# A change to a kernel

A Trainium2 kernel in raw Bass for eight cores. Each change is traced through the code before it is run; then its result is given, and at the end why.

## The inputs

From the reference program:

~~~python
kernel_name = 'mk_recurrent_d1_jaxref_r8_26de62'
~~~

The reference program's inputs, by name, type and shape, before any split over the cores:

~~~text
L0_attn_hidden_states: float32 [2, 1024, 512]
L0_attn_up_w: float32 [128, 512]
L0_attn_gate_w: float32 [128, 512]
L0_attn_local_point: float32 [128]
L0_attn_local_approx_output: float32 [512, 128]
L0_attn_fuse_weight: float32 [512, 128, 6]
L0_attn_discount_factor: float32 [6]
L0_attn_ffn_gate_w: float32 [1248, 512]
L0_attn_ffn_up_w: float32 [1248, 512]
L0_attn_ffn_down_w: float32 [512, 1248]
L0_ffn_gate_t: int32 [1792, 512]
L0_ffn_up_t: int32 [1792, 512]
L0_ffn_down_t: int32 [512, 1792]
L0_ffn_gate_s: float32 [1792]
L0_ffn_up_s: float32 [1792]
L0_ffn_down_s: float32 [512]
~~~

## The kernel

This version passes the check below.

~~~python
import math
from contextlib import ExitStack
import concourse.bass as bass
from concourse import mybir
P = 128
F32 = mybir.dt.float32
F32R = mybir.dt.float32r
F16 = mybir.dt.float16
I32 = mybir.dt.int32
ALU = mybir.AluOpType
ACT = mybir.ActivationFunctionType
CORES = 8
ALL_ROWS = 2048
ROWS = ALL_ROWS // CORES
RT = ROWS // P
H = 512
KT = H // P
S = 128
G = 6
FA, FB = 1792, 1248
JA = FA // P
JB = (FB + P - 1) // P
CW = KT * P
CHUNK = 3 * CW
GATE, UP, DOWN = PARTS = tuple(slice(i * CW, (i + 1) * CW) for i in range(3))
ORDER = "BBABABAABAABABAABAABAAAB"
UNITS = len(ORDER)
NTH = [ORDER[:u].count(ORDER[u]) for u in range(UNITS)]
UNIT_A = [u for u in range(UNITS) if ORDER[u] == "A"]
UNIT_B = [u for u in range(UNITS) if ORDER[u] == "B"]
assert len(UNIT_A) == JA and len(UNIT_B) == JB
RAW = 6
INTS = 4
WD = 4
WB = 4
HB = 3
WARM = 20
SPLIT = 2
TERM_AFTER = {u: n // 2 for n, u in enumerate(UNIT_A) if n % 2 == 0}
FUSE_AFTER = {u: n // 2 for n, u in enumerate(UNIT_A) if n % 2 == 1}
XS = 2.0 ** 11
HALF = H // 2
EPS = 1e-5
KEEP = 2.5
RESULTS = ((0, slice(0, H)), (1, slice(0, HALF)), (1, slice(HALF, H)))
GSC, USC, LP, DISC = 0, JA, 2 * JA, 2 * JA + 1
VEC = 2 * JA + 1 + G
def build(nc, x, wA, wB, wlocal, wfuse, vec, dscale, out):
    with ExitStack() as ctx:
        def sb(name, shape, dt):
            return ctx.enter_context(nc.sbuf_tensor(name, shape, dt))
        def psum(name):
            return ctx.enter_context(nc.psum_tensor(name, [P, 512], F32))
        def sem(name):
            return ctx.enter_context(nc.semaphore(name))
        xrow = sb("xrow", [P, RT, H], F32)
        xn = sb("xn", [P, RT, H], F32)
        res = xn
        xhi = sb("xhi", [P, KT, ROWS], F32R)
        xlo = sb("xlo", [P, KT, ROWS], F32R)
        xhi16 = sb("xhi16", [P, KT, ROWS], F16)
        xlo16 = sb("xlo16", [P, KT, ROWS], F16)
        bn = sb("bn", [P, RT, 6], F32)
        mv = sb("mv", [P, RT, 2], F32)
        negm = sb("negm", [P, 1], F32)
        rstd = sb("rstd", [P, RT], F32)
        eps = sb("eps", [P, 1], F32)
        unused = sb("unused", [P, 2], F32)
        ident = sb("ident", [P, P], F32)
        idle = sb("idle", [P, ROWS], F16)
        raw = sb("raw", [P, RAW, CHUNK], F32)
        wint = sb("wint", [P, INTS, 2 * CW], F16)
        wdown = sb("wdown", [P, WD, CW], F32R)
        whi = sb("whi", [P, WB, CHUNK], F32R)
        wlo = sb("wlo", [P, WB, CHUNK], F32R)
        lraw = sb("lraw", [P, 2 * CW], F32)
        lhi = sb("lhi", [P, 2 * CW], F32R)
        llo = sb("llo", [P, 2 * CW], F32R)
        fraw = sb("fraw", [P, G + 1, H], F32)
        fhi = sb("fhi", [P, G + 1, H], F32R)
        flo = sb("flo", [P, G + 1, H], F32R)
        vecs = sb("vecs", [P, VEC], F32)
        em = sb("em", [P, G], F32)
        euler = sb("euler", [P, G], F32)
        minus = sb("minus", [P, G], F32)
        dsb = sb("dsb", [P, H], F32)
        sg = sb("sg", [P, 2, ROWS], F32)
        h32 = sb("h32", [P, 2, ROWS], F32)
        hhi = sb("hhi", [P, HB, ROWS], F32R)
        hlo = sb("hlo", [P, HB, ROWS], F32R)
        up = sb("up", [P, 2, ROWS], F32)
        delta = sb("delta", [P, ROWS], F32)
        near = sb("near", [P, ROWS], F32)
        thi = sb("thi", [P, G + 1, ROWS], F32R)
        tlo = sb("tlo", [P, G + 1, ROWS], F32R)
        g = lraw[:, :].rearrange("p (i h) -> p i h", i=RT)
        late = sb("late", [P, HALF], F32)
        pair = [(psum(f"gate{i}"), psum(f"up{i}")) for i in range(2)]
        acc_a = [psum(f"acc_a{i}") for i in range(RT)]
        acc_b = [psum(f"acc_b{i}") for i in range(RT)]
        last_bank = pair[1][0]
        s_x = [sem(f"s_x{i}") for i in range(RT)]
        s_vec = sem("s_vec")
        s_ds = sem("s_ds")
        s_local = [sem(f"s_local{i}") for i in range(2)]
        s_fuse = [sem(f"s_fuse{m}") for m in range(G + 1)]
        s_part = [[sem(f"s_part{u}_{p}") for p in range(3)] for u in range(SPLIT)]
        s_raw = [sem(f"s_raw{i}") for i in range(RAW)]
        s_out = [sem(f"s_out{i}") for i in range(RT + 1)]
        s_eps = sem("s_eps")
        s_idle = sem("s_idle")
        s_xhi16 = sem("s_xhi16")
        s_xlo16 = sem("s_xlo16")
        s_scales = sem("s_scales")
        s_zero = sem("s_zero")
        s_id = sem("s_id")
        s_bn = sem("s_bn")
        s_ag = sem("s_ag")
        s_sd = sem("s_sd")
        s_neg = sem("s_neg")
        s_rs = sem("s_rs")
        s_xn = [sem(f"s_xn{i}") for i in range(RT)]
        s_T = sem("s_T")
        s_xhi = sem("s_xhi")
        s_xlo = sem("s_xlo")
        s_lhi = sem("s_lhi")
        s_llo = sem("s_llo")
        s_em = sem("s_em")
        s_pow = sem("s_pow")
        s_fhi = sem("s_fhi")
        s_flo = sem("s_flo")
        s_int = sem("s_int")
        s_wdown = sem("s_wdown")
        s_whi = sem("s_whi")
        s_wlo = sem("s_wlo")
        s_gate = sem("s_gate")
        s_up = sem("s_up")
        s_silu = sem("s_silu")
        s_free = sem("s_free")
        s_hhi = sem("s_hhi")
        s_hlo = sem("s_hlo")
        s_down = sem("s_down")
        s_dve = sem("s_dve")
        s_term = sem("s_term")
        s_ascaled = sem("s_ascaled")
        s_g = sem("s_g")
        s_s = sem("s_s")
        s_res = sem("s_res")
        block = ctx.enter_context(nc.Block())
        def banks(u):
            return pair[(u + 1) % 2]
        def landed(u, part):
            if u < SPLIT:
                return s_part[u][part], 16
            return s_raw[u % RAW], 16 * (u // RAW + (u % RAW >= SPLIT))
        def turned(i):
            return acc_b[i][:, :].rearrange("p (k r) -> p k r", k=KT)
        @block.sync
        def _(sp):
            def source(u):
                n = NTH[u]
                return (wA if ORDER[u] == "A" else wB)[:, n * CHUNK:(n + 1) * CHUNK]
            def target(u):
                to = raw[:, u % RAW, :]
                return to.bitcast(I32) if ORDER[u] == "A" else to
            for i in range(RT):
                sp.dma_start(xrow[:, i, :], x[i * P:(i + 1) * P, :]).then_inc(s_x[i], 16)
            for n in range(2):
                part = slice((1 - n) * CW, (2 - n) * CW)
                sp.dma_start(lraw[:, part], wlocal[:, part]).then_inc(s_local[n], 16)
            for u in range(SPLIT):
                for p, part in enumerate(PARTS):
                    sp.dma_start(target(u)[:, part], source(u)[:, part]).then_inc(s_part[u][p], 16)
            for u in range(SPLIT, UNITS):
                before = u - RAW
                if before >= 0:
                    if ORDER[before] == "A":
                        sp.wait_ge(s_int, NTH[before] + 1)
                        sp.wait_ge(s_wdown, NTH[before] + 1)
                    else:
                        sp.wait_ge(s_wlo, 3 * NTH[before] + 3)
                sp.dma_start(target(u), source(u)).then_inc(s_raw[u % RAW], 16)
                if u in FUSE_AFTER:
                    m = FUSE_AFTER[u]
                    sp.dma_start(fraw[:, m, :], wfuse[:, m * H:(m + 1) * H]).then_inc(s_fuse[m], 16)
            sp.dma_start(dsb[:, :], dscale).then_inc(s_ds, 16)
            for n, (i, cols) in enumerate(RESULTS):
                sp.wait_ge(s_res, n + 1)
                sp.dma_start(out[i * P:(i + 1) * P, cols], res[:, i, cols]).then_inc(s_out[n], 16)
            for n in range(len(RESULTS)):
                sp.wait_ge(s_out[n], 16)
        @block.gpsimd
        def _(pool):
            pool.memset(ident[:, :], 0.0).then_inc(s_zero, 1)
            pool.wait_ge(s_zero, 1)
            pool.affine_select(out=ident[:, :], in_=ident[:, :], compare_op=ALU.not_equal, fill=1.0, base=0,
                               pattern=[[-1, P]], channel_multiplier=1).then_inc(s_id, 1)
            pool.memset(euler[:, :], math.e).then_inc(s_pow, 1)
            pool.wait_ge(s_neg, 1)
            pool.wait_ge(s_rs, 1)
            pool.tensor_scalar(xn[:, 0, :], xrow[:, 0, :], negm[:, 0:1], rstd[:, 0:1], ALU.add, ALU.mult)\
                .then_inc(s_xn[0], 1)
            for n in range(2):
                part = slice((1 - n) * CW, (2 - n) * CW)
                pool.wait_ge(s_local[n], 16)
                pool.tensor_scalar(lhi[:, part], lraw[:, part], 1.0, 1.0, ALU.mult, ALU.mult).then_inc(s_lhi, 1)
            pool.wait_ge(s_vec, 16)
            pool.tensor_scalar(minus[:, :], vecs[:, DISC:DISC + G], -1.0, 1.0, ALU.mult, ALU.mult).then_inc(s_pow, 1)
            pool.wait_ge(s_pow, 2)
            pool.tensor_tensor(minus[:, 1:G], minus[:, 1:G], vecs[:, DISC:DISC + G - 1], ALU.add).then_inc(s_pow, 1)
            pool.wait_ge(s_pow, 3)
            pool.tensor_tensor(em[:, :], euler[:, :], minus[:, :], ALU.pow).then_inc(s_em, 1)
        @block.scalar
        def _(act):
            def integers_down(u):
                a = NTH[u]
                act.wait_ge(*landed(u, 2))
                if a >= WD:
                    act.wait_ge(s_down, UNIT_A[a - WD] + 1)
                act.activation(wdown[:, a % WD, :], raw[:, u % RAW, DOWN].bitcast(I32), ACT.Copy).then_inc(s_wdown, 1)
            def weights_high(u, p):
                b = NTH[u]
                act.wait_ge(*landed(u, p))
                if b >= WB and p == 0:
                    act.wait_ge(s_down, UNIT_B[b - WB] + 1)
                act.activation(whi[:, b % WB, PARTS[p]], raw[:, u % RAW, PARTS[p]], ACT.Copy).then_inc(s_whi, 1)
            def fuse_high(m):
                act.wait_ge(s_fuse[m], 16)
                act.activation(fhi[:, m, :], fraw[:, m, :], ACT.Copy).then_inc(s_fhi, 1)
            act.dma_start(vecs[:, :], vec).then_inc(s_vec, 16)
            act.wait_ge(s_eps, 1)
            act.activation(unused[:, 0:1], eps[:, :], ACT.Sqrt)
            for i in range(RT):
                act.wait_ge(s_ag, i + 1)
                act.activation(rstd[:, i:i + 1], mv[:, i, 1:2], ACT.Sqrt, bias=eps[:, 0:1]).then_inc(s_sd, 1)
                if i == 0:
                    act.activation(negm[:, :], mv[:, 0, 0:1], ACT.Copy, scale=-1.0).then_inc(s_neg, 1)
            for i in range(RT):
                act.wait_ge(s_T, i + 1)
                act.activation(xhi[:, :, i * P:(i + 1) * P], turned(i), ACT.Copy).then_inc(s_xhi, 1)
            act.activation(unused[:, 1:2], eps[:, :], ACT.Silu)
            weights_high(0, 0)
            weights_high(0, 1)
            for i in range(RT):
                act.wait_ge(s_xlo, i + 1)
                act.activation(xhi16[:, :, i * P:(i + 1) * P], turned(i), ACT.Copy, scale=XS).then_inc(s_xhi16, 1)
            weights_high(0, 2)
            for p in range(3):
                weights_high(1, p)
            act.wait_ge(s_scales, 2)
            for u in range(UNITS):
                coming = ORDER[u + 2] if u + 2 < UNITS else None
                act.wait_ge(s_gate, u + 2)
                act.activation(sg[:, u % 2, :], banks(u)[0][:, 0:ROWS], ACT.Silu,
                               scale=vecs[:, GSC + NTH[u]:GSC + NTH[u] + 1] if ORDER[u] == "A" else 1.0).then_inc(s_silu, 1)
                if coming == "B":
                    weights_high(u + 2, 0)
                act.wait_ge(s_free, u + 2)
                if u >= HB:
                    act.wait_ge(s_down, u - HB + 1)
                act.activation(hhi[:, u % HB, :], h32[:, u % 2, :], ACT.Copy).then_inc(s_hhi, 1)
                if coming == "A":
                    integers_down(u + 2)
                if coming == "B":
                    weights_high(u + 2, 1)
                    weights_high(u + 2, 2)
                if u in FUSE_AFTER:
                    fuse_high(FUSE_AFTER[u])
            for i in range(RT):
                act.wait_ge(s_ascaled, i + 1)
                act.activation(g[:, i, :], g[:, i, :], ACT.Silu).then_inc(s_g, 1)
        @block.vector
        def _(dve):
            steps = [0]
            def link(ins):
                steps[0] += 1
                ins.then_inc(s_dve, 1)
                dve.wait_ge(s_dve, steps[0])
            def stats(i):
                dve.wait_ge(s_x[i], 16)
                dve.bn_stats(bn[:, i, :], xrow[:, i, :]).then_inc(s_bn, 1)
            def aggregate(i):
                dve.wait_ge(s_bn, i + 1)
                dve.bn_aggr(mv[:, i, :], bn[:, i, :]).then_inc(s_ag, 1)
            def inverse(i):
                dve.wait_ge(s_sd, i + 1)
                dve.reciprocal(rstd[:, i:i + 1], rstd[:, i:i + 1]).then_inc(s_rs, 1)
            def local_low(n):
                part = slice((1 - n) * CW, (2 - n) * CW)
                dve.wait_ge(s_lhi, n + 1)
                dve.tensor_tensor(llo[:, part], lraw[:, part], lhi[:, part].bitcast(F32), ALU.subtract).then_inc(s_llo, 1)
            def weights_low(u, p):
                b, part = NTH[u], PARTS[p]
                if b >= WB and p == 0:
                    dve.wait_ge(s_down, UNIT_B[b - WB] + 1)
                dve.wait_ge(s_whi, 3 * b + p + 1)
                dve.tensor_tensor(wlo[:, b % WB, part], raw[:, u % RAW, part], whi[:, b % WB, part].bitcast(F32),
                                  ALU.subtract).then_inc(s_wlo, 1)
            def integers(u):
                a = NTH[u]
                dve.wait_ge(*landed(u, 1))
                if a >= INTS:
                    dve.wait_ge(s_up, UNIT_A[a - INTS] + 2)
                dve.tensor_scalar(wint[:, a % INTS, :], raw[:, u % RAW, 0:2 * CW].bitcast(I32), 1.0, None, ALU.mult)\
                    .then_inc(s_int, 1)
            def fuse_low(m):
                dve.wait_ge(s_fhi, m + 1)
                dve.tensor_tensor(flo[:, m, :], fraw[:, m, :], fhi[:, m, :].bitcast(F32), ALU.subtract).then_inc(s_flo, 1)
            def local_out():
                distance, projection = banks(-1)
                dve.wait_ge(s_gate, 1)
                dve.tensor_scalar(delta[:, :], distance[:, 0:ROWS], vecs[:, LP:LP + 1], None, ALU.subtract).then_inc(s_dve, 1)
                dve.wait_ge(s_up, 1)
                dve.tensor_scalar(up[:, 0, :], projection[:, 0:ROWS], 1.0, None, ALU.mult).then_inc(s_free, 1)
                steps[0] += 1
                dve.wait_ge(s_dve, steps[0])
                link(dve.scalar_tensor_tensor(out=near[:, :], in0=delta[:, :], scalar=KEEP, in1=delta[:, :],
                                              op0=ALU.is_le, op1=ALU.mult))
                link(dve.scalar_tensor_tensor(out=near[:, :], in0=delta[:, :], scalar=-KEEP, in1=near[:, :],
                                              op0=ALU.is_ge, op1=ALU.mult))
                dve.wait_ge(s_free, 1)
            def term(m):
                old, new = up[:, (m + 1) % 2, :], up[:, m % 2, :]
                if m:
                    if m == 1:
                        dve.wait_ge(s_em, 1)
                    link(dve.scalar_tensor_tensor(out=new, in0=old, scalar=em[:, m - 1:m], in1=(near if m == 5 else delta)[:, :],
                                                  op0=ALU.mult, op1=ALU.mult))
                link(dve.tensor_scalar(thi[:, m, :], new, 1.0, None, ALU.mult))
                dve.tensor_tensor(tlo[:, m, :], new, thi[:, m, :].bitcast(F32), ALU.subtract).then_inc(s_term, 1)
            dve.memset(idle[:, :], 0.0).then_inc(s_idle, 1)
            dve.memset(eps[:, :], EPS).then_inc(s_eps, 1)
            stats(0)
            aggregate(0)
            stats(1)
            inverse(0)
            aggregate(1)
            inverse(1)
            dve.wait_ge(s_rs, 2)
            dve.tensor_scalar(xn[:, 1, :], xrow[:, 1, :], mv[:, 1, 0:1], rstd[:, 1:2], ALU.subtract, ALU.mult)\
                .then_inc(s_xn[1], 1)
            for i in range(RT):
                rows = slice(i * P, (i + 1) * P)
                dve.wait_ge(s_xhi, i + 1)
                dve.tensor_tensor(xlo[:, :, rows], turned(i), xhi[:, :, rows].bitcast(F32), ALU.subtract).then_inc(s_xlo, 1)
            local_low(0)
            local_low(1)
            weights_low(0, 0)
            weights_low(0, 1)
            dve.wait_ge(s_vec, 16)
            for scales in (slice(GSC, GSC + JA), slice(USC, USC + JA)):
                dve.tensor_scalar(vecs[:, scales], vecs[:, scales], 1.0 / XS, None, ALU.mult).then_inc(s_scales, 1)
            local_out()
            for i in range(RT):
                rows = slice(i * P, (i + 1) * P)
                dve.wait_ge(s_xhi16, i + 1)
                dve.scalar_tensor_tensor(out=xlo16[:, :, rows], in0=turned(i), scalar=XS, in1=xhi16[:, :, rows],
                                         op0=ALU.mult, op1=ALU.subtract).then_inc(s_xlo16, 1)
            weights_low(0, 2)
            for p in range(3):
                weights_low(1, p)
            dve.wait_ge(s_scales, 2)
            for u in range(UNITS):
                coming = ORDER[u + 2] if u + 2 < UNITS else None
                dve.wait_ge(s_up, u + 2)
                dve.wait_ge(s_silu, u + 1)
                dve.scalar_tensor_tensor(out=h32[:, u % 2, :], in0=banks(u)[1][:, 0:ROWS],
                                         scalar=vecs[:, USC + NTH[u]:USC + NTH[u] + 1] if ORDER[u] == "A" else 1.0,
                                         in1=sg[:, u % 2, :], op0=ALU.mult, op1=ALU.mult).then_inc(s_free, 1)
                if coming == "A":
                    integers(u + 2)
                if coming == "B":
                    weights_low(u + 2, 0)
                dve.wait_ge(s_hhi, u + 1)
                dve.tensor_tensor(hlo[:, u % HB, :], h32[:, u % 2, :], hhi[:, u % HB, :].bitcast(F32), ALU.subtract)\
                    .then_inc(s_hlo, 1)
                if coming == "B":
                    weights_low(u + 2, 1)
                    weights_low(u + 2, 2)
                if u in TERM_AFTER:
                    term(TERM_AFTER[u])
                if u in FUSE_AFTER:
                    fuse_low(FUSE_AFTER[u])
            dve.wait_ge(s_ds, 16)
            dve.wait_ge(s_down, UNIT_A[-1] + 1)
            for i in range(RT):
                dve.tensor_tensor(g[:, i, :], acc_a[i][:, :], dsb[:, :], ALU.mult).then_inc(s_ascaled, 1)
            def scaled(dst, part, i, cols):
                link(dve.tensor_tensor(dst, part, g[:, i, cols], ALU.mult))
            dve.wait_ge(s_g, RT)
            for n, (i, cols) in enumerate(RESULTS):
                if n < 2:
                    dve.wait_ge(s_s, n + 1)
                scaled(res[:, i, cols], acc_b[i][:, cols], i, cols)
                whole = dve.tensor_tensor(res[:, i, cols], res[:, i, cols], xrow[:, i, cols], ALU.add)
                if n < 2:
                    whole.then_inc(s_res, 1)
                else:
                    link(whole)
                    dve.wait_ge(s_s, n + 1)
                    scaled(late[:, :], last_bank[:, 0:HALF], i, cols)
                    dve.tensor_tensor(res[:, i, cols], res[:, i, cols], late[:, :], ALU.add).then_inc(s_res, 1)
        @block.tensor
        def _(pe):
            def keep_warm(n):
                for _ in range(n):
                    pe.matmul(pair[1][0][:, 0:ROWS], idle[:, 0:P], idle[:, :], start=True, stop=True)
            def times(bank, w, rows, first=False, final=False):
                for k in range(KT):
                    ins = pe.matmul(bank[:, 0:ROWS], w[:, k * P:(k + 1) * P], rows[:, k, :],
                                    start=(first and k == 0), stop=(final and k == KT - 1))
                return ins
            def local():
                distance, projection = banks(-1)
                far, near_by = slice(CW, 2 * CW), slice(0, CW)
                pe.wait_ge(s_xhi, RT)
                pe.wait_ge(s_lhi, 1)
                times(distance, lhi[:, far], xhi, first=True)
                pe.wait_ge(s_lhi, 2)
                times(projection, lhi[:, near_by], xhi, first=True)
                pe.wait_ge(s_llo, 1)
                times(distance, llo[:, far], xhi)
                pe.wait_ge(s_xlo, RT)
                times(distance, lhi[:, far], xlo, final=True).then_inc(s_gate, 1)
                times(projection, lhi[:, near_by], xlo)
                pe.wait_ge(s_llo, 2)
                times(projection, llo[:, near_by], xhi, final=True).then_inc(s_up, 1)
            def gate_up(u):
                n = NTH[u]
                if u >= 1:
                    pe.wait_ge(s_free, u)
                gate, up_bank = banks(u)
                if ORDER[u] == "A":
                    w = wint[:, n % INTS, :]
                    pe.wait_ge(s_int, n + 1)
                    if n == 0:
                        pe.wait_ge(s_xlo16, RT)
                    times(gate, w[:, GATE], xhi16, first=True)
                    times(gate, w[:, GATE], xlo16, final=True).then_inc(s_gate, 1)
                    times(up_bank, w[:, UP], xhi16, first=True)
                    times(up_bank, w[:, UP], xlo16, final=True).then_inc(s_up, 1)
                else:
                    hi, lo = whi[:, n % WB, :], wlo[:, n % WB, :]
                    pe.wait_ge(s_wlo, 3 * n + 1)
                    times(gate, hi[:, GATE], xhi, first=True)
                    times(gate, hi[:, GATE], xlo)
                    times(gate, lo[:, GATE], xhi, final=True).then_inc(s_gate, 1)
                    pe.wait_ge(s_wlo, 3 * n + 2)
                    times(up_bank, hi[:, UP], xhi, first=True)
                    times(up_bank, hi[:, UP], xlo)
                    times(up_bank, lo[:, UP], xhi, final=True).then_inc(s_up, 1)
            def down_passes(u):
                n = NTH[u]
                if ORDER[u] == "A":
                    wd = wdown[:, n % WD, :]
                    return [(hhi, wd), (hlo, wd)]
                wd = whi[:, n % WB, DOWN]
                return [(hhi, wd), (hlo, wd), (hhi, wlo[:, n % WB, DOWN])]
            def down(u):
                n = NTH[u]
                pe.wait_ge(s_hlo, u + 1)
                if ORDER[u] == "A":
                    pe.wait_ge(s_wdown, n + 1)
                    acc, last = acc_a, n == JA - 1
                else:
                    pe.wait_ge(s_wlo, 3 * n + 3)
                    if n == 0:
                        pe.wait_ge(s_xlo16, RT)
                    acc, last = acc_b, False
                passes = down_passes(u)
                for i in range(RT):
                    for p, (h, w) in enumerate(passes):
                        ins = pe.matmul(acc[i][:, :], h[:, u % HB, i * P:(i + 1) * P], w,
                                        start=(n == 0 and p == 0), stop=(last and p == len(passes) - 1))
                ins.then_inc(s_down, 1)
            def taylor_and_last_down(bank, i, cols, start):
                rows, u = slice(i * P, (i + 1) * P), UNITS - 1
                for m in range(G + 1):
                    for p, (a, w) in enumerate(((thi, fhi), (tlo, fhi), (thi, flo))):
                        pe.matmul(bank, a[:, m, rows], w[:, m, cols], start=(start and m == 0 and p == 0), stop=False)
                pe.wait_ge(s_hlo, UNITS)
                passes = down_passes(u)
                for p, (h, w) in enumerate(passes):
                    ins = pe.matmul(bank, h[:, u % HB, rows], w[:, cols], start=False, stop=(p == len(passes) - 1))
                ins.then_inc(s_s, 1)
            pe.wait_ge(s_idle, 1)
            keep_warm(WARM)
            pe.wait_ge(s_id, 1)
            for i in range(RT):
                pe.wait_ge(s_xn[i], 1)
                for k in range(KT):
                    ins = pe.transpose(acc_b[i][:, k * P:(k + 1) * P], xn[:, i, k * P:(k + 1) * P], ident[:, :])
                ins.then_inc(s_T, 1)
            local()
            for u in range(UNITS):
                gate_up(u)
                if u >= 2:
                    down(u - 2)
            down(UNITS - 2)
            pe.wait_ge(s_wlo, 3 * JB)
            pe.wait_ge(s_term, G + 1)
            pe.wait_ge(s_flo, G + 1)
            for n, (i, cols) in enumerate(RESULTS):
                if n == 2:
                    pe.wait_ge(s_free, UNITS)
                taylor_and_last_down(last_bank[:, 0:HALF] if n == 2 else acc_b[i][:, cols], i, cols, n == 2)
def kernel(**inputs):
    import numpy as np
    import concourse.bacc as bacc
    from concourse.bass_utils import run_bass_kernel_spmd as run
    def pad_tiles(w, tiles):
        return np.concatenate([w, np.zeros((tiles * P - w.shape[0], w.shape[1]), w.dtype)])
    def first(w, tiles):
        return pad_tiles(w, tiles).reshape(tiles, P, KT, P).transpose(3, 0, 2, 1).reshape(P, tiles, CW)
    def second(w, tiles):
        return pad_tiles(w.T, tiles).reshape(tiles, P, H).transpose(1, 0, 2)
    def chunks(gate, up, down, tiles):
        return np.stack([first(gate, tiles), first(up, tiles), second(down, tiles)], axis=2).reshape(P, tiles * CHUNK)
    a = {k: np.asarray(v) for k, v in inputs.items()}
    shared = {
        "wA": chunks(a["L0_ffn_gate_t"], a["L0_ffn_up_t"], a["L0_ffn_down_t"], JA),
        "wB": chunks(a["L0_attn_ffn_gate_w"], a["L0_attn_ffn_up_w"], a["L0_attn_ffn_down_w"], JB),
        "wlocal": np.concatenate([first(a["L0_attn_up_w"], 1)[:, 0], first(a["L0_attn_gate_w"], 1)[:, 0]], axis=1),
        "wfuse": np.concatenate([a["L0_attn_local_approx_output"].T[:, None], a["L0_attn_fuse_weight"].transpose(1, 2, 0)],
                                axis=1).reshape(P, (G + 1) * H),
        "vec": np.concatenate([a["L0_ffn_gate_s"].reshape(JA, P).T, a["L0_ffn_up_s"].reshape(JA, P).T,
                               a["L0_attn_local_point"].reshape(P, 1),
                               np.broadcast_to(a["L0_attn_discount_factor"], (P, G))], axis=1),
        "dscale": np.broadcast_to(a["L0_ffn_down_s"], (P, H)),
    }
    shared = {k: np.ascontiguousarray(v) for k, v in shared.items()}
    rows = a["L0_attn_hidden_states"].reshape(CORES, ROWS, H)
    maps = [{"x": np.ascontiguousarray(rows[c]), **shared} for c in range(CORES)]
    nc = bacc.Bacc("TRN2", target_bir_lowering=False, num_devices=CORES)
    order = ("x", "wA", "wB", "wlocal", "wfuse", "vec", "dscale")
    args = [nc.dram_tensor(f"in_{k}", maps[0][k].shape, mybir.dt.from_np(maps[0][k].dtype), kind="ExternalInput").ap()
            for k in order]
    out = nc.dram_tensor("out", (ROWS, H), F32, kind="ExternalOutput").ap()
    build(nc, *args, out)
    r = run(nc, [{f"in_{k}": v for k, v in m.items()} for m in maps], core_ids=list(range(CORES)))
    return np.concatenate([r.results[c]["out"] for c in range(CORES)]).reshape(2, ALL_ROWS // 2, H)
~~~

## The check

Each version is built for the chip and then run in the instruction-level simulator with its race detector on. The run must end, and the outputs must be finite and agree with the reference within bounds. A version can fail by a data race, a semaphore race, a deadlock, NaN or inf, wrong values, a read of memory that it has not written, or a refusal by the build. The simulator fills memory that was never written with NaN and refuses most reads of bytes that still belong to an earlier tile. The race detector takes semaphore waits and drains, with what follows from them, as order. Queue order serves between TensorE's matmuls and transposes, except in the row-tile case below; on another engine it does not order a compute instruction's write after an earlier compute instruction's read, whatever the distance. It also counts as data races, when nothing orders them, two engines on one PSUM bank and 32-partition quadrant, reads included; two matmuls from different row tiles of one tiling mode into one bank and quadrant; and two Pool instructions in which different Q7 cores both read or both write the same 16 partitions, the cores being counted from each operand's start partition. A wait on an engine's compute instruction covers its earlier compute instructions. Most reads of SBUF or PSUM bytes last written under another tensor's name are refused, padding included.

## Change 1, to the kernel above

~~~diff
--- before.py
+++ after.py
@@ -23,7 +23,7 @@
 CW = KT * P
 CHUNK = 3 * CW
 GATE, UP, DOWN = PARTS = tuple(slice(i * CW, (i + 1) * CW) for i in range(3))
-ORDER = "BBABABAABAABABAABAABAAAB"
+ORDER = "BBBABAABAABAABABAABAAAAB"
 UNITS = len(ORDER)
 NTH = [ORDER[:u].count(ORDER[u]) for u in range(UNITS)]
 UNIT_A = [u for u in range(UNITS) if ORDER[u] == "A"]
@@ -34,10 +34,12 @@
 WD = 4
 WB = 4
 HB = 3
-WARM = 20
-SPLIT = 2
+WARM = 24
+FILL = 2
+SPLIT = 3
 TERM_AFTER = {u: n // 2 for n, u in enumerate(UNIT_A) if n % 2 == 0}
 FUSE_AFTER = {u: n // 2 for n, u in enumerate(UNIT_A) if n % 2 == 1}
+LOCAL_PARTS = (slice(CW, CW + CW // 2), slice(CW + CW // 2, 2 * CW), slice(0, CW))
 XS = 2.0 ** 11
 HALF = H // 2
 EPS = 1e-5
@@ -96,13 +98,14 @@
         g = lraw[:, :].rearrange("p (i h) -> p i h", i=RT)
         late = sb("late", [P, HALF], F32)
         pair = [(psum(f"gate{i}"), psum(f"up{i}")) for i in range(2)]
-        acc_a = [psum(f"acc_a{i}") for i in range(RT)]
-        acc_b = [psum(f"acc_b{i}") for i in range(RT)]
+        turned = ctx.enter_context(nc.psum_tensor("turned", [P, KT, 512], F32))
+        acc_a = [turned[:, i, :] for i in range(RT)]
+        acc_b = [turned[:, RT + i, :] for i in range(RT)]
         last_bank = pair[1][0]
         s_x = [sem(f"s_x{i}") for i in range(RT)]
         s_vec = sem("s_vec")
         s_ds = sem("s_ds")
-        s_local = [sem(f"s_local{i}") for i in range(2)]
+        s_local = [sem(f"s_local{i}") for i in range(3)]
         s_fuse = [sem(f"s_fuse{m}") for m in range(G + 1)]
         s_part = [[sem(f"s_part{u}_{p}") for p in range(3)] for u in range(SPLIT)]
         s_raw = [sem(f"s_raw{i}") for i in range(RAW)]
@@ -121,7 +124,8 @@
         s_rs = sem("s_rs")
         s_xn = [sem(f"s_xn{i}") for i in range(RT)]
         s_T = sem("s_T")
-        s_xhi = sem("s_xhi")
+        s_xhi_act = sem("s_xhi_act")
+        s_xhi_dve = sem("s_xhi_dve")
         s_xlo = sem("s_xlo")
         s_lhi = sem("s_lhi")
         s_llo = sem("s_llo")
@@ -131,8 +135,8 @@
         s_flo = sem("s_flo")
         s_int = sem("s_int")
         s_wdown = sem("s_wdown")
-        s_whi = sem("s_whi")
-        s_wlo = sem("s_wlo")
+        s_whi = [sem(f"s_whi{p}") for p in range(3)]
+        s_wlo = [sem(f"s_wlo{p}") for p in range(3)]
         s_gate = sem("s_gate")
         s_up = sem("s_up")
         s_silu = sem("s_silu")
@@ -153,8 +157,8 @@
             if u < SPLIT:
                 return s_part[u][part], 16
             return s_raw[u % RAW], 16 * (u // RAW + (u % RAW >= SPLIT))
-        def turned(i):
-            return acc_b[i][:, :].rearrange("p (k r) -> p k r", k=KT)
+        def both(n):
+            return slice(2 * n, 2 * n + 2)
         @block.sync
         def _(sp):
             def source(u):
@@ -165,12 +169,12 @@
                 return to.bitcast(I32) if ORDER[u] == "A" else to
             for i in range(RT):
                 sp.dma_start(xrow[:, i, :], x[i * P:(i + 1) * P, :]).then_inc(s_x[i], 16)
-            for n in range(2):
-                part = slice((1 - n) * CW, (2 - n) * CW)
+            for n, part in enumerate(LOCAL_PARTS):
                 sp.dma_start(lraw[:, part], wlocal[:, part]).then_inc(s_local[n], 16)
-            for u in range(SPLIT):
-                for p, part in enumerate(PARTS):
-                    sp.dma_start(target(u)[:, part], source(u)[:, part]).then_inc(s_part[u][p], 16)
+            for u, p in ((0, 0), (0, 1), (1, 0), (1, 1), (0, 2), (2, 0), (2, 1), (1, 2), (2, 2)):
+                sp.dma_start(target(u)[:, PARTS[p]], source(u)[:, PARTS[p]]).then_inc(s_part[u][p], 16)
+                if u == 0 and p == 1:
+                    sp.dma_start(vecs[:, :], vec).then_inc(s_vec, 16)
             for u in range(SPLIT, UNITS):
                 before = u - RAW
                 if before >= 0:
@@ -178,7 +182,8 @@
                         sp.wait_ge(s_int, NTH[before] + 1)
                         sp.wait_ge(s_wdown, NTH[before] + 1)
                     else:
-                        sp.wait_ge(s_wlo, 3 * NTH[before] + 3)
+                        for p in range(3):
+                            sp.wait_ge(s_wlo[p], NTH[before] + 1)
                 sp.dma_start(target(u), source(u)).then_inc(s_raw[u % RAW], 16)
                 if u in FUSE_AFTER:
                     m = FUSE_AFTER[u]
@@ -200,8 +205,7 @@
             pool.wait_ge(s_rs, 1)
             pool.tensor_scalar(xn[:, 0, :], xrow[:, 0, :], negm[:, 0:1], rstd[:, 0:1], ALU.add, ALU.mult)\
                 .then_inc(s_xn[0], 1)
-            for n in range(2):
-                part = slice((1 - n) * CW, (2 - n) * CW)
+            for n, part in enumerate(LOCAL_PARTS):
                 pool.wait_ge(s_local[n], 16)
                 pool.tensor_scalar(lhi[:, part], lraw[:, part], 1.0, 1.0, ALU.mult, ALU.mult).then_inc(s_lhi, 1)
             pool.wait_ge(s_vec, 16)
@@ -223,11 +227,10 @@
                 act.wait_ge(*landed(u, p))
                 if b >= WB and p == 0:
                     act.wait_ge(s_down, UNIT_B[b - WB] + 1)
-                act.activation(whi[:, b % WB, PARTS[p]], raw[:, u % RAW, PARTS[p]], ACT.Copy).then_inc(s_whi, 1)
+                act.activation(whi[:, b % WB, PARTS[p]], raw[:, u % RAW, PARTS[p]], ACT.Copy).then_inc(s_whi[p], 1)
             def fuse_high(m):
                 act.wait_ge(s_fuse[m], 16)
                 act.activation(fhi[:, m, :], fraw[:, m, :], ACT.Copy).then_inc(s_fhi, 1)
-            act.dma_start(vecs[:, :], vec).then_inc(s_vec, 16)
             act.wait_ge(s_eps, 1)
             act.activation(unused[:, 0:1], eps[:, :], ACT.Sqrt)
             for i in range(RT):
@@ -235,21 +238,21 @@
                 act.activation(rstd[:, i:i + 1], mv[:, i, 1:2], ACT.Sqrt, bias=eps[:, 0:1]).then_inc(s_sd, 1)
                 if i == 0:
                     act.activation(negm[:, :], mv[:, 0, 0:1], ACT.Copy, scale=-1.0).then_inc(s_neg, 1)
-            for i in range(RT):
-                act.wait_ge(s_T, i + 1)
-                act.activation(xhi[:, :, i * P:(i + 1) * P], turned(i), ACT.Copy).then_inc(s_xhi, 1)
+            for k in (0, 2):
+                act.wait_ge(s_T, k + 1)
+                act.activation(xhi[:, k, :], turned[:, k, 0:ROWS], ACT.Copy).then_inc(s_xhi_act, 1)
             act.activation(unused[:, 1:2], eps[:, :], ACT.Silu)
             weights_high(0, 0)
             weights_high(0, 1)
-            for i in range(RT):
-                act.wait_ge(s_xlo, i + 1)
-                act.activation(xhi16[:, :, i * P:(i + 1) * P], turned(i), ACT.Copy, scale=XS).then_inc(s_xhi16, 1)
-            weights_high(0, 2)
-            for p in range(3):
-                weights_high(1, p)
-            act.wait_ge(s_scales, 2)
+            for n in range(2):
+                act.wait_ge(s_xlo, n + 1)
+                act.activation(xhi16[:, both(n), :], turned[:, both(n), 0:ROWS], ACT.Copy, scale=XS).then_inc(s_xhi16, 1)
+            weights_high(1, 0)
+            weights_high(1, 1)
             for u in range(UNITS):
                 coming = ORDER[u + 2] if u + 2 < UNITS else None
+                if u == UNIT_A[0]:
+                    act.wait_ge(s_scales, 2)
                 act.wait_ge(s_gate, u + 2)
                 act.activation(sg[:, u % 2, :], banks(u)[0][:, 0:ROWS], ACT.Silu,
                                scale=vecs[:, GSC + NTH[u]:GSC + NTH[u] + 1] if ORDER[u] == "A" else 1.0).then_inc(s_silu, 1)
@@ -264,6 +267,9 @@
                 if coming == "B":
                     weights_high(u + 2, 1)
                     weights_high(u + 2, 2)
+                if u == 0:
+                    weights_high(0, 2)
+                    weights_high(1, 2)
                 if u in FUSE_AFTER:
                     fuse_high(FUSE_AFTER[u])
             for i in range(RT):
@@ -285,17 +291,16 @@
             def inverse(i):
                 dve.wait_ge(s_sd, i + 1)
                 dve.reciprocal(rstd[:, i:i + 1], rstd[:, i:i + 1]).then_inc(s_rs, 1)
-            def local_low(n):
-                part = slice((1 - n) * CW, (2 - n) * CW)
-                dve.wait_ge(s_lhi, n + 1)
+            def local_low(part, halves):
+                dve.wait_ge(s_lhi, halves)
                 dve.tensor_tensor(llo[:, part], lraw[:, part], lhi[:, part].bitcast(F32), ALU.subtract).then_inc(s_llo, 1)
             def weights_low(u, p):
                 b, part = NTH[u], PARTS[p]
                 if b >= WB and p == 0:
                     dve.wait_ge(s_down, UNIT_B[b - WB] + 1)
-                dve.wait_ge(s_whi, 3 * b + p + 1)
+                dve.wait_ge(s_whi[p], b + 1)
                 dve.tensor_tensor(wlo[:, b % WB, part], raw[:, u % RAW, part], whi[:, b % WB, part].bitcast(F32),
-                                  ALU.subtract).then_inc(s_wlo, 1)
+                                  ALU.subtract).then_inc(s_wlo[p], 1)
             def integers(u):
                 a = NTH[u]
                 dve.wait_ge(*landed(u, 1))
@@ -308,17 +313,19 @@
                 dve.tensor_tensor(flo[:, m, :], fraw[:, m, :], fhi[:, m, :].bitcast(F32), ALU.subtract).then_inc(s_flo, 1)
             def local_out():
                 distance, projection = banks(-1)
+                dve.wait_ge(s_vec, 16)
                 dve.wait_ge(s_gate, 1)
                 dve.tensor_scalar(delta[:, :], distance[:, 0:ROWS], vecs[:, LP:LP + 1], None, ALU.subtract).then_inc(s_dve, 1)
                 dve.wait_ge(s_up, 1)
                 dve.tensor_scalar(up[:, 0, :], projection[:, 0:ROWS], 1.0, None, ALU.mult).then_inc(s_free, 1)
                 steps[0] += 1
                 dve.wait_ge(s_dve, steps[0])
+                dve.wait_ge(s_free, 1)
+            def nearby():
                 link(dve.scalar_tensor_tensor(out=near[:, :], in0=delta[:, :], scalar=KEEP, in1=delta[:, :],
                                               op0=ALU.is_le, op1=ALU.mult))
                 link(dve.scalar_tensor_tensor(out=near[:, :], in0=delta[:, :], scalar=-KEEP, in1=near[:, :],
                                               op0=ALU.is_ge, op1=ALU.mult))
-                dve.wait_ge(s_free, 1)
             def term(m):
                 old, new = up[:, (m + 1) % 2, :], up[:, m % 2, :]
                 if m:
@@ -337,28 +344,28 @@
             aggregate(1)
             inverse(1)
             dve.wait_ge(s_rs, 2)
-            dve.tensor_scalar(xn[:, 1, :], xrow[:, 1, :], mv[:, 1, 0:1], rstd[:, 1:2], ALU.subtract, ALU.mult)\
-                .then_inc(s_xn[1], 1)
-            for i in range(RT):
-                rows = slice(i * P, (i + 1) * P)
-                dve.wait_ge(s_xhi, i + 1)
-                dve.tensor_tensor(xlo[:, :, rows], turned(i), xhi[:, :, rows].bitcast(F32), ALU.subtract).then_inc(s_xlo, 1)
-            local_low(0)
-            local_low(1)
+            for n in range(2):
+                cols = slice(n * HALF, (n + 1) * HALF)
+                dve.tensor_scalar(xn[:, 1, cols], xrow[:, 1, cols], mv[:, 1, 0:1], rstd[:, 1:2], ALU.subtract, ALU.mult)\
+                    .then_inc(s_xn[1], 1)
+            for k in (1, 3):
+                dve.wait_ge(s_T, k + 1)
+                dve.tensor_scalar(xhi[:, k, :], turned[:, k, 0:ROWS], 1.0, None, ALU.mult).then_inc(s_xhi_dve, 1)
+            for n in range(2):
+                dve.wait_ge(s_xhi_act, n + 1)
+                dve.wait_ge(s_xhi_dve, n + 1)
+                dve.tensor_tensor(xlo[:, both(n), :], turned[:, both(n), 0:ROWS], xhi[:, both(n), :].bitcast(F32), ALU.subtract)\
+                    .then_inc(s_xlo, 1)
+            local_low(slice(CW, 2 * CW), 2)
+            local_low(slice(0, CW), 3)
             weights_low(0, 0)
             weights_low(0, 1)
+            local_out()
+            weights_low(1, 0)
+            weights_low(1, 1)
             dve.wait_ge(s_vec, 16)
             for scales in (slice(GSC, GSC + JA), slice(USC, USC + JA)):
                 dve.tensor_scalar(vecs[:, scales], vecs[:, scales], 1.0 / XS, None, ALU.mult).then_inc(s_scales, 1)
-            local_out()
-            for i in range(RT):
-                rows = slice(i * P, (i + 1) * P)
-                dve.wait_ge(s_xhi16, i + 1)
-                dve.scalar_tensor_tensor(out=xlo16[:, :, rows], in0=turned(i), scalar=XS, in1=xhi16[:, :, rows],
-                                         op0=ALU.mult, op1=ALU.subtract).then_inc(s_xlo16, 1)
-            weights_low(0, 2)
-            for p in range(3):
-                weights_low(1, p)
             dve.wait_ge(s_scales, 2)
             for u in range(UNITS):
                 coming = ORDER[u + 2] if u + 2 < UNITS else None
@@ -377,6 +384,16 @@
                 if coming == "B":
                     weights_low(u + 2, 1)
                     weights_low(u + 2, 2)
+                if u == 0:
+                    weights_low(0, 2)
+                    for n in range(2):
+                        dve.wait_ge(s_xhi16, n + 1)
+                        dve.scalar_tensor_tensor(out=xlo16[:, both(n), :], in0=turned[:, both(n), 0:ROWS], scalar=XS,
+                                                 in1=xhi16[:, both(n), :], op0=ALU.mult, op1=ALU.subtract).then_inc(s_xlo16, 1)
+                if u == 1:
+                    weights_low(1, 2)
+                if u == 2:
+                    nearby()
                 if u in TERM_AFTER:
                     term(TERM_AFTER[u])
                 if u in FUSE_AFTER:
@@ -410,42 +427,57 @@
                     ins = pe.matmul(bank[:, 0:ROWS], w[:, k * P:(k + 1) * P], rows[:, k, :],
                                     start=(first and k == 0), stop=(final and k == KT - 1))
                 return ins
-            def local():
+            def some(bank, w, rows, k, first=False, final=False):
+                return pe.matmul(bank[:, 0:ROWS], w[:, k * P:(k + 1) * P], rows[:, k, :], start=first, stop=final)
+            def local_and_first():
                 distance, projection = banks(-1)
+                gate, up_bank = banks(0)
                 far, near_by = slice(CW, 2 * CW), slice(0, CW)
-                pe.wait_ge(s_xhi, RT)
-                pe.wait_ge(s_lhi, 1)
-                times(distance, lhi[:, far], xhi, first=True)
-                pe.wait_ge(s_lhi, 2)
+                for k in range(KT):
+                    pe.wait_ge(s_lhi, k // 2 + 1)
+                    pe.wait_ge(s_xhi_dve if k % 2 else s_xhi_act, k // 2 + 1)
+                    some(distance, lhi[:, far], xhi, k, first=(k == 0))
+                keep_warm(FILL)
+                pe.wait_ge(s_lhi, 3)
                 times(projection, lhi[:, near_by], xhi, first=True)
+                for k in range(KT):
+                    pe.wait_ge(s_xlo, k // 2 + 1)
+                    some(distance, lhi[:, far], xlo, k)
+                times(projection, lhi[:, near_by], xlo)
                 pe.wait_ge(s_llo, 1)
-                times(distance, llo[:, far], xhi)
-                pe.wait_ge(s_xlo, RT)
-                times(distance, lhi[:, far], xlo, final=True).then_inc(s_gate, 1)
-                times(projection, lhi[:, near_by], xlo)
+                times(distance, llo[:, far], xhi, final=True).then_inc(s_gate, 1)
+                pe.wait_ge(s_whi[0], 1)
+                times(gate, whi[:, 0, GATE], xhi, first=True)
                 pe.wait_ge(s_llo, 2)
                 times(projection, llo[:, near_by], xhi, final=True).then_inc(s_up, 1)
+                pe.wait_ge(s_whi[1], 1)
+                times(up_bank, whi[:, 0, UP], xhi, first=True)
+                times(gate, whi[:, 0, GATE], xlo)
+                pe.wait_ge(s_wlo[0], 1)
+                times(gate, wlo[:, 0, GATE], xhi, final=True).then_inc(s_gate, 1)
+                times(up_bank, whi[:, 0, UP], xlo)
+                pe.wait_ge(s_wlo[1], 1)
+                times(up_bank, wlo[:, 0, UP], xhi, final=True).then_inc(s_up, 1)
             def gate_up(u):
                 n = NTH[u]
-                if u >= 1:
-                    pe.wait_ge(s_free, u)
+                pe.wait_ge(s_free, u)
                 gate, up_bank = banks(u)
                 if ORDER[u] == "A":
                     w = wint[:, n % INTS, :]
                     pe.wait_ge(s_int, n + 1)
                     if n == 0:
-                        pe.wait_ge(s_xlo16, RT)
+                        pe.wait_ge(s_xlo16, 2)
                     times(gate, w[:, GATE], xhi16, first=True)
                     times(gate, w[:, GATE], xlo16, final=True).then_inc(s_gate, 1)
                     times(up_bank, w[:, UP], xhi16, first=True)
                     times(up_bank, w[:, UP], xlo16, final=True).then_inc(s_up, 1)
                 else:
                     hi, lo = whi[:, n % WB, :], wlo[:, n % WB, :]
-                    pe.wait_ge(s_wlo, 3 * n + 1)
+                    pe.wait_ge(s_wlo[0], n + 1)
                     times(gate, hi[:, GATE], xhi, first=True)
                     times(gate, hi[:, GATE], xlo)
                     times(gate, lo[:, GATE], xhi, final=True).then_inc(s_gate, 1)
-                    pe.wait_ge(s_wlo, 3 * n + 2)
+                    pe.wait_ge(s_wlo[1], n + 1)
                     times(up_bank, hi[:, UP], xhi, first=True)
                     times(up_bank, hi[:, UP], xlo)
                     times(up_bank, lo[:, UP], xhi, final=True).then_inc(s_up, 1)
@@ -463,9 +495,9 @@
                     pe.wait_ge(s_wdown, n + 1)
                     acc, last = acc_a, n == JA - 1
                 else:
-                    pe.wait_ge(s_wlo, 3 * n + 3)
+                    pe.wait_ge(s_wlo[2], n + 1)
                     if n == 0:
-                        pe.wait_ge(s_xlo16, RT)
+                        pe.wait_ge(s_xlo16, 2)
                     acc, last = acc_b, False
                 passes = down_passes(u)
                 for i in range(RT):
@@ -486,18 +518,20 @@
             pe.wait_ge(s_idle, 1)
             keep_warm(WARM)
             pe.wait_ge(s_id, 1)
-            for i in range(RT):
-                pe.wait_ge(s_xn[i], 1)
-                for k in range(KT):
-                    ins = pe.transpose(acc_b[i][:, k * P:(k + 1) * P], xn[:, i, k * P:(k + 1) * P], ident[:, :])
-                ins.then_inc(s_T, 1)
-            local()
-            for u in range(UNITS):
+            pe.wait_ge(s_xn[0], 1)
+            for k in range(KT):
+                pe.transpose(turned[:, k, 0:P], xn[:, 0, k * P:(k + 1) * P], ident[:, :])
+            for k in range(KT):
+                pe.wait_ge(s_xn[1], k // 2 + 1)
+                pe.transpose(turned[:, k, P:2 * P], xn[:, 1, k * P:(k + 1) * P], ident[:, :]).then_inc(s_T, 1)
+            keep_warm(FILL)
+            local_and_first()
+            for u in range(1, UNITS):
                 gate_up(u)
                 if u >= 2:
                     down(u - 2)
             down(UNITS - 2)
-            pe.wait_ge(s_wlo, 3 * JB)
+            pe.wait_ge(s_wlo[2], JB)
             pe.wait_ge(s_term, G + 1)
             pe.wait_ge(s_flo, G + 1)
             for n, (i, cols) in enumerate(RESULTS):
~~~

### Trace

1. The diff, hunk by hunk:
   - ORDER becomes `BBBABAABAABAABABAAAAB`-style with units 0, 1, 2 = B, 3 = A, 4 = B, 5 and 6 = A. WARM is 24, FILL 2, SPLIT 3, and LOCAL_PARTS has three slices.
   - One PSUM tensor `turned` [P, 4, 512] replaces four one-bank tensors. acc_a = banks 0 and 1, acc_b = banks 2 and 3.
   - `s_local` grows to 3, `s_xhi` splits by engine, and `s_whi` and `s_wlo` become one semaphore per part.
   - SP: new order of the part DMAs, and the `vecs` load moves here. Raw reuse waits on `s_wlo[p] >= NTH[before] + 1`.
   - Pool: three local pieces.
   - ACT: xhi for k = 0, 2; xhi16 by bank pairs; the `s_scales` wait moves to unit 3; parts (0,2) and (1,2) move behind u == 0.
   - DVE: xn[1] in halves; xhi for k = 1, 3; xlo by pairs; (0,2) and xlo16 move to u == 0, (1,2) to u == 1, nearby() to u == 2.
   - PE: transposes by bank, `local_and_first`, loop from 1, waits on per-part counts.

2. PSUM space: the pair takes 4 banks and `turned` 4 × 512 × 4 = 8192 bytes, which is 4 banks. The sum is 8 banks, exactly the 16 KiB per partition. Each matmul output stays in one bank.

3. Do the early reads of `turned` collide? PE writes x0 into all four banks, then x1 into bank k with `s_T` = k+1. ACT reads bank 0 at `s_T >= 1` and bank 2 at 3; DVE reads bank 1 at 2 and bank 3 at 4. For xlo n = 0 (banks 0, 1) DVE waits `s_xhi_act >= 1`, while ACT can only be in bank 2. For n = 1 it waits for 2. xhi16 follows `s_xlo >= n+1`, and xlo16 follows `s_xhi16 >= n+1`. Every pair on one bank is ordered.

4. xn halves: columns 0:256 hold k = 0, 1, and PE waits `s_xn[1] >= k // 2 + 1`, so k = 0, 1 need 1 and k = 2, 3 need 2. This matches.

5. Local weights: far is columns 512:1024. k = 0, 1 lie in the first piece (512:768) with `s_lhi >= 1`, and k = 2, 3 in the second with 2. `local_low(slice(CW, 2 * CW), 2)` and `(slice(0, CW), 3)` wait for what they read. PE waits `s_llo` 1 for far and 2 for near. The counts agree.

6. Banks of the local outputs: banks(-1) = pair[0], banks(0) = pair[1]. `keep_warm(FILL)` writes pair[1][0] before `times(gate, ..., first=True)`, which starts afresh. DVE reads distance after `s_gate` 1 while PE works in projection and pair[1]. gate_up(1) rewrites pair[0] after `s_free >= 1`, raised by the projection read, which covers the earlier delta read. The four groups lie in four banks, so no `first_mm` clears another's bits.

7. Can it deadlock? PE needs `s_wlo[0] >= 1` and `s_wlo[1] >= 1` for unit 0; DVE issues (0,0) and (0,1) before local_out. (1,0) and (1,1) follow, and (2,0) comes after h32(0). ACT issues weights_high(2,0) before its `s_free` wait. No cycle appears. ACT reads scales only for A units, the first being 3, behind `s_scales >= 2`. DVE's LP column is not among the scaled columns.

8. Per-part counters assume that units raise them in order of b. Is that so for part 2? On ACT at u = 0, coming is ORDER[2] = B: `weights_high(u + 2, 2)` runs first, then `weights_high(0, 2)`, `weights_high(1, 2)`. So `s_whi[2]` goes 1 for unit 2, 2 for unit 0, 3 for unit 1. On DVE at u = 0, weights_low(2,2) waits `s_whi[2] >= 3`, hence for all three; the later weights_low(0,2) and (1,2) are covered by that wait. The ACT side is sound.

9. Now `s_wlo[2]`. DVE order: u = 0 gives weights_low(2,2) (value 1), then weights_low(0,2) (value 2), then the two xlo16. At u = 1 coming is A: integers(3), hlo(1), then weights_low(1,2) (value 3).

10. Consumer down(0), at PE u = 2: `pe.wait_ge(s_wlo[2], n + 1)` is 1, met by unit 2's part. However n == 0 also waits `s_xlo16 >= 2`, which comes after weights_low(0,2) on DVE. This one is saved by that wait.

11. Consumer down(1), at PE u = 3: n = 1, so it waits `s_wlo[2] >= 2`, met by (2,2) and (0,2), both at u = 0. The third pass reads `wlo[:, 1, DOWN]`, written by weights_low(1,2), value 3. Other waits before it: gate_up(3) takes `s_free >= 3` (h32 of unit 1), `s_int >= 1` (integers(3)), `s_xlo16 >= 2`; down(1) takes `s_hlo >= 2` (hlo(1)). All four precede weights_low(1,2) on DVE. Nothing orders that write before the matmul's read. In time the matmuls of gate_up(3) may give DVE enough room, so values may be right, but no order exists.

12. Consumer SP, raw reuse. u = 6 has before = 0, B: it waits 1 on each `s_wlo[p]`. `s_wlo[2] >= 1` is met by weights_low(2,2). The DMA into raw slot 0 then overwrites the DOWN part that `weights_low(0, 2)` still has to read as `raw[:, 0, part]`. ACT's read of that slot is covered, since (2,2) waited for `s_whi[2] >= 3`; DVE's is not. u = 7, before = 1: `s_wlo[2] >= 2` is met before weights_low(1,2) reads slot 1. SP's earlier waits in the loop are none for u < 6, so nothing closes either. u = 8, before = 2: value 3 is raised last by (1,2), and covers (2,2).

13. Later B units: down(2) waits 3, so all three are in; unit 4 (b = 3) raises 4 in order. The end wait `s_wlo[2] >= JB` is right. Parts 0 and 1 run in the order 0, 1, 2, so their counts hold.

14. Is it a semaphore race instead? All increments of `s_wlo[2]` come from one engine in a fixed order, so each wait is met by a definite increment; it is only the wrong one. The fault is in the data accesses.

15. Weighing: the PSUM layout, local phase and startup hold. The missing orders are the DMA into raw slots 0 and 1 against the DVE reads, and down(1)'s read of `wlo[:, 1, DOWN]` against its DVE write. They are absent on every schedule, and a detector that follows waits should report them whatever the timing. Stale values or NaN would need unlucky timing. The forecast is a data race, with the raw slot 0 reuse or down(1) named first.

Verdict before the run: it fails with a data race (chance of passing: 4 in 100).

### Result

The version failed with a data race.

~~~text
RaceCondition: Single-core race (core 0)
WRITE(raw) without proper synchronization with prior op READ(raw) which is DVE instruction #30, but this WRITE is only synchronized with DVE instructions through #29. The current op is SDMA packets on HWDGE queue of SP (qSPDynamicHW) engines 0,1,2,3,4,5,6,7,8,9,10,11,12,13,14,15 (#19 on engine 0).
Prior Instruction I-494 : DVE TensorTensor wait:S[s_whi2]>=1 out=[dt.float32r@wlo_set+1024:[[6144, 128], [1, 512]]] in=[dt.float32@raw_set+1024:[[9216, 128], [1, 512]], dt.float32@whi_set+1024:[[6144, 128], [1, 512]]] op=AluOpType.subtract  update:S[s_wlo2]++1
Current Instruction I-74 :  SP DMACopy wait:S[s_wlo2]>=1 out=[dt.int32@raw_set:[[9216, 128], [1, 1536]]] in=[dt.int32@in_wA_set+3072:[[21504, 128], [1, 1536]]] queue=qSPDynamicHW mode=Copy oob_is_err=True cce_op=AluOpType.bypass single_packet=False ant_dge_precooked=True  update:S[s_raw0]+=16
~~~

## Trying a fix

Step 12 found this. I-494 is `weights_low(0, 2)`, DVE #30; I-74, the DMA of unit 6 into slot 0, waits `s_wlo2` >= 1, which `weights_low(2, 2)`, #29, already raises. Part 2 must count in unit order, as `s_whi[2]` must on ACT (step 8), curing down(1) too.

~~~diff
--- before.py
+++ after.py
@@ -267,8 +267,9 @@
                 if coming == "B":
                     weights_high(u + 2, 1)
-                    weights_high(u + 2, 2)
+                    if u:
+                        weights_high(u + 2, 2)
                 if u == 0:
-                    weights_high(0, 2)
-                    weights_high(1, 2)
+                    for first_units in range(3):
+                        weights_high(first_units, 2)
                 if u in FUSE_AFTER:
                     fuse_high(FUSE_AFTER[u])
@@ -384,5 +385,6 @@
                 if coming == "B":
                     weights_low(u + 2, 1)
-                    weights_low(u + 2, 2)
+                    if u:
+                        weights_low(u + 2, 2)
                 if u == 0:
                     weights_low(0, 2)
@@ -393,4 +395,5 @@
                 if u == 1:
                     weights_low(1, 2)
+                    weights_low(2, 2)
                 if u == 2:
                     nearby()
~~~

Part 2 now runs for units 0, 1, 2 on ACT and DVE, so values 1, 2 and 3 of `s_wlo[2]` name those units, for SP at units 6, 7 and 8 and for down(0), down(1) and down(2). `weights_low(2, 2)` moves to u == 1, before `s_wlo[2] >= 3` is needed at PE u = 4, so no cycle is seen. Counts and space are unchanged. The remaining risk is a fault elsewhere in the large change that the first message hid. Chance of passing: 90 in 100.

The patched version passed the check.

The pass confirms that raising part 2 in unit order leaves no race that the check reports; the version was not run on a chip. The patch cures the fault. It gives up the early place of unit 2's part 2: one iteration later on DVE, and behind two copies on ACT. The cause's "as `s_whi[2]` must on ACT" holds for the new DVE order; in the failing version the ACT order was covered, as step 8 found. None of the three hunks was tested alone.

## Why change 1 failed

The rule that decides the case is in the check's text and the message: a wait covers an engine's instructions only through the one that raised the count. In the first kernel a single counter, with targets `3 * NTH[before] + 3`, was raised in unit order, so the target for a unit named that unit's own part.

The ACT move goes with the DVE move because DVE waits `s_whi[2] >= b + 1`. Once `weights_low(0, 2)` comes first, its wait for 1 would be met by unit 2's copy.

The overview of the Trainium skill says that the engines are independent and that unsynchronized access to the same memory is a real hazard. A chip is therefore exposed too, though DVE may often finish first; this was not run.

The trace in hindsight. The forecast was right. Step 12 decided it, naming the exact pair, with steps 8 and 9 giving the order of the increments. A false detail is in step 1: "`BBBABAABAABAABABAAAAB`-style" has 21 letters, 9 of them B, while the asserts need 14 A and 10 B, 24 in all; the unit types it lists for 0 to 6 are right. The second fault, down(1) passing `s_wlo[2] >= 2` before `weights_low(1, 2)`, and the slot 1 reuse at unit 7 were not reported in this run. Both follow from the same order, and the patched version has neither. Its pass also settles, for the checker, the doubts over `turned`, the local phase and deadlock, where the patch leaves the layout and the local phase unchanged.

To carry over. When the order of the instructions that raise a counter changes, as when some producers are moved later, list its increments in program order. For every wait for n, DMA slot reuse included, check that the work it is meant to cover is at or before the n-th increment, or that another wait covers it.
